# Reassigning PSUM banks, reordering the per-group PE schedule and shifting the select fill counts in the windowed GNN edge loop

A Trainium2 kernel in raw Bass, reviewed for correctness before it was run.

## The reference

~~~python
import numpy as np
import jax
import jax.numpy as jnp
def _softmax(x, axis=-1):
    return jax.nn.softmax(x, axis=axis)
def _gelu(x):
    return jax.nn.gelu(x, approximate=True)
def _silu(x):
    return jax.nn.silu(x)
def _sigmoid(x):
    return jax.nn.sigmoid(x)
def _layernorm(x, axis=-1, eps=1e-05):
    m = jnp.mean(x, axis=axis, keepdims=True)
    v = jnp.var(x, axis=axis, keepdims=True)
    return (x - m) / jnp.sqrt(v + eps)
def _scatter_add(tgt, idx, src, axis=0):
    return tgt.at[idx].add(src)
def _segment_sum(src, seg, n):
    return jax.ops.segment_sum(src, seg, n)
kernel_name = 'mk_gnn_resnorm_d1_gnn_r8_6ab0a4'
def setup_inputs(seed: int=0):
    np.random.seed(seed)
    _w = jnp.asarray
    def _rec_inputs():
        import jax
        import jax.numpy as jnp
        _gk = jax.random.key(seed)
        x = -0.0005121 + 1.001 * jax.random.normal(jax.random.fold_in(_gk, 1), (6250, 64), jnp.float32)
        src = jax.random.randint(jax.random.fold_in(_gk, 2), (200000,), 0, 6250, jnp.int32)
        dst = jax.random.randint(jax.random.fold_in(_gk, 3), (200000,), 0, 6250, jnp.int32)
        _o = jnp.argsort(dst, stable=True)
        src = src[_o]
        dst = dst[_o]
        return (x, src, dst)
    x, src, dst = _rec_inputs()
    def _L0_gnn_setup():
        import jax, jax.numpy as jnp
        import numpy as np
        N_NODES = 6250
        N_EDGES = 100000
        IN_CH = 64
        HID = 128
        OUT_CH = 64
        BN_EPS = 1e-05
        key = jax.random.key(seed)
        k = jax.random.split(key, 6)
        x = jax.random.normal(k[0], (N_NODES, IN_CH), dtype=jnp.float32)
        edge_index = jax.random.randint(k[1], (2, N_EDGES), 0, N_NODES, dtype=jnp.int64)
        gamma = jnp.ones((IN_CH,), dtype=jnp.float32)
        beta = jnp.zeros((IN_CH,), dtype=jnp.float32)
        W1 = jax.random.normal(k[2], (2 * IN_CH, HID), dtype=jnp.float32) * 0.05
        b1 = jnp.zeros((HID,), dtype=jnp.float32)
        W2 = jax.random.normal(k[3], (HID, OUT_CH), dtype=jnp.float32) * 0.05
        b2 = jnp.zeros((OUT_CH,), dtype=jnp.float32)
        return {'x': x, 'edge_index': edge_index, 'gamma': gamma, 'beta': beta, 'W1': W1, 'b1': b1, 'W2': W2, 'b2': b2}
    _L0_gnn_all = _L0_gnn_setup()
    _L0_gnn_in = {k: v for k, v in _L0_gnn_all.items() if k in ('gamma', 'beta', 'W1', 'b1', 'W2', 'b2')}
    del _L0_gnn_all
    return {'x': x, 'src': src, 'dst': dst, 'L0_gnn_gamma': _L0_gnn_in['gamma'], 'L0_gnn_beta': _L0_gnn_in['beta'], 'L0_gnn_W1': _L0_gnn_in['W1'], 'L0_gnn_b1': _L0_gnn_in['b1'], 'L0_gnn_W2': _L0_gnn_in['W2'], 'L0_gnn_b2': _L0_gnn_in['b2']}
def reference(x, src, dst, L0_gnn_gamma, L0_gnn_beta, L0_gnn_W1, L0_gnn_b1, L0_gnn_W2, L0_gnn_b2):
    import jax
    import jax.numpy as jnp
    def _L0_gnn_ref(x, edge_index, gamma, beta, W1, b1, W2, b2):
        import jax, jax.numpy as jnp
        import numpy as np
        N_NODES = 6250
        N_EDGES = 100000
        IN_CH = 64
        HID = 128
        OUT_CH = 64
        BN_EPS = 1e-05
        mean = jnp.mean(x, axis=0)
        var = jnp.mean(jnp.square(x - mean), axis=0)
        xn = (x - mean) * jax.lax.rsqrt(var + BN_EPS) * gamma + beta
        src = edge_index[0]
        dst = edge_index[1]
        xi = xn[dst]
        xj = xn[src]
        feat = jnp.concatenate([xi, xj - xi], axis=-1)
        h = jax.nn.relu(feat @ W1 + b1)
        msg = h @ W2 + b2
        agg = jax.ops.segment_max(msg, dst, num_segments=N_NODES)
        agg = jnp.where(jnp.isfinite(agg), agg, 0.0)
        return jax.nn.relu(agg)
    edge_index = jnp.stack([src, dst])
    x = _layernorm(x + _L0_gnn_ref(x, edge_index, L0_gnn_gamma, L0_gnn_beta, L0_gnn_W1, L0_gnn_b1, L0_gnn_W2, L0_gnn_b2), axis=-1)
    return x
_drawn_inputs = setup_inputs
def setup_inputs(seed=0):
    import zlib
    import numpy as np
    out = dict(_drawn_inputs(seed))
    spreads = {'L0_gnn_gamma': (1.0, 0.2),
     'L0_gnn_beta': (0.0, 0.504),
     'L0_gnn_b1': (0.0, 0.1),
     'L0_gnn_b2': (0.0, 0.1)}
    factors = {}
    for name, (base, spread) in spreads.items():
        noise = np.random.default_rng([zlib.crc32(name.encode()), seed]).standard_normal(out[name].shape)
        drawn = base * np.exp(spread * noise) if base else spread * noise
        out[name] = jnp.asarray(drawn.astype(out[name].dtype))
    for name, factor in factors.items():
        out[name] = (out[name] * factor).astype(out[name].dtype)
    return out
~~~

## The kernel before

This version failed with a data race:

~~~text
PsumBankConflict: PSUM bank conflict (core 0): PE WRITE(ps_m) and the earlier DVE READ(ps_m) both use PSUM bank 3, partitions 0-31, and nothing orders them: the earlier instruction is DVE instruction #113 and engine PE is only synchronized with DVE instructions through #112. Two engines may not access one 2048-byte PSUM bank within the same 32-partition quadrant at the same time, reads included and whether or not their bytes overlap (here partitions 0-125 on DVE and 0-63 on PE): the bank is one single-ported RAM per partition and the hardware does not arbitrate. On trn2 the NEFF runs to completion and NRT reports TRAINIUM_NC_ERROR_TYPE_PSUM_COLLISION (NRT_EXEC_COMPLETED_WITH_ERR, code 1004), a colliding read can return corrupted data and a colliding Activation or DVE write is mostly dropped; measured for every pairing of a PE write, an Activation read or write and a DVE read or write in one block, clean across quadrants and across banks. Order the two with a semaphore wait, or put them on different banks. (neuron-cc's scheduler fences such pairs, in a pass concourse does not run; Tile serializes the accesses to each PSUM bank.)
[cut]
~~~

Parts that the change does not touch are left out, as marked.

~~~python
import concourse.bass as bass
import concourse.mybir as mybir
import numpy as np
from contextlib import ExitStack
def edge_conv_program(nc, x, src, dst, gamma, beta, W1, b1, W2, b2, out):
    f32, i32, bf16 = mybir.dt.float32, mybir.dt.int32, mybir.dt.bfloat16
    ALU, ACT, AX = mybir.AluOpType, mybir.ActivationFunctionType, mybir.AxisListType
    P = 128
    N, C = x.shape
    E = src.shape[0]
    HID = W1.shape[1]
    C1 = C + 1
    TG = 4
    GE = TG * P
    WI = 2
    WE = WI * GE
    SL = 42
    NPC = 3
    SR = SL * NPC
    WB = 7
    IG = WB * WI
    ITERS = -(-E // (2 * WE * WB))
    NW = ITERS * WB
    NI = NW * WI
    S = NW * WE
    BASE = (0, E - S)
    TILES = S // P
    SB = 112
    NB = TILES // SB
    PN, TN = 125, N // 125
    XG = -(-TN // TG)
    NOH = 10
    EARLY, AHEAD = 6, 4
    BT = 2 * TN
    FILL = [(3, 0, 3, 0), (2, 2, 2, 0)] + [(2, 2, 2, 1)] * 4 + [(4, 1, 2, 1)] + [(2, 2, 2, 1)] * 6 + [(4, 1, 1, 0), (0, 1, 1, 1), (0, 1, 0, 0)]
    NS = 4
    SLOT = [p % NS for p in range(WB)]
    VISITS = [sum(SLOT[p] == s for p in range(WB)) for s in range(NS)]
    LB = NW - WB
    SELECTED = (IG // 2 - 1, IG - 1)
    GATHERED = [k for k in range(IG) if k not in SELECTED]
    NG = len(GATHERED)
    HALF = NG // 2
    ROWS = 64 + SL
    GATHERS = IG * TG * 2
    HG = HALF * TG * 2
    GATHER_CUTS = [(0, 2), (2, 4), (4, 6)]
    SCALE = -(2.0 ** 112)
    EPS = 1e-5
    FAR = 1.0e6
    GT = -(-E // P)
    ND = 8
    assert C == 64 and HID == P and S <= E < 2 * S and TILES == NB * SB and N == PN * TN and NW <= P
    assert E - S >= 1 and HG <= SB * 2 and sum(sum(f) for f in FILL) == BT and BT % NOH == 0
    keys_dram = nc.dram_tensor("keys_dram", [NW, 2 * WE], bf16, kind="Internal").ap()
    reset_dram = nc.dram_tensor("reset_dram", [NW, 2 * WE], bf16, kind="Internal").ap()
    a_dram = nc.dram_tensor("a_dram", [N + SL, NPC, HID], bf16, kind="Internal").ap()
    xp_dram = nc.dram_tensor("xp_dram", [N + SL, C], f32, kind="Internal").ap()
    ctx = ExitStack()
    with ctx:
        def sb(name, shape, dt=f32):
            return ctx.enter_context(nc.sbuf_tensor(name, shape, dt))
        def pb(name, shape, dt=f32):
            return ctx.enter_context(nc.psum_tensor(name, shape, dt))
        def sem(name):
            return ctx.enter_context(nc.semaphore(name))
# ... lines 67 to 132 left out
        msg = sb("msg", [C1, P])
        acc = sb("acc", [P, C1])
        xblk = sb("xblk", [P, C])
        cen_sq = sb("cen_sq", [P, C])
        nrm = sb("nrm", [P, 5])
        yblk = sb("yblk", [P, C])
        src_tv = src_t[:, :].rearrange("p (h b e) -> p h b e", h=2, b=NB)
        src_b = src_t[0:PN, 0:2 * GE]
        xn = late[:, 0:TN * C].rearrange("p (t c) -> p t c", c=C)
        xg = late[:, 0:2 * GE].rearrange("p (u e) -> p u e", u=2)
        onehot = late[0:SR, 2 * GE:4 * GE].bitcast(bf16).rearrange("p (u h e) -> p u h e", u=2, h=2)
        pick = late[:, 4 * GE:4 * GE + 2 * TG * 2 * SL].rearrange("p (u n s) -> p u n s", u=2, s=SL)
        node_key = late[0:PN, 4 * GE + 2 * TG * 2 * SL:].bitcast(bf16)
        a_st = oh[:, :, :].rearrange("p n e -> p (n e)")[:, 0:NS * TG * NPC * HID]\
            .rearrange("p (s t w c) -> p s t w c", s=NS, t=TG, w=NPC)
        res, cen = part[:, :], part_sq[:, :]
        xt = best[0:C, 0:N]
        xc = kb[:, :, :].rearrange("p s e -> p (s e)").bitcast(f32)[0:PN, 0:TN * C].rearrange("p (t c) -> p t c", c=C)
        src_f = rb[:, :, :].rearrange("p s e -> p (s e)").bitcast(f32)[0:SB, 0:2 * NB * P]\
            .rearrange("p (h b e) -> p h b e", h=2, b=NB)
        last_r = hid[0:NW, :, :, :].rearrange("p a h e -> p a (h e)")
        ps_x = pb("ps_x", [P, GE])
        ps_h = pb("ps_h", [HID, 2, GE])
        ps_m = pb("ps_m", [P, GE])
        ps_rows = pb("ps_rows", [P, GE])
        ps_acc = pb("ps_acc", [P, GE])
        ps_g = pb("ps_g", [P, GE])
        ps_k = pb("ps_k", [P, GE])
        acc_v = ps_acc[0:ROWS, 0:WB * C1].rearrange("p (w c) -> p w c", c=C1)
        slots_ps = ps_acc[:, WB * C1:WB * C1 + SL]
        slots_v = slots_ps.rearrange("p (a n) -> p a n", a=1).to_broadcast([P, TG * 2, SL])
        ps_xt = [ps_x, ps_rows]
        ps_a = [ps_x, ps_m, ps_rows]
        ps_order = ps_acc[0:1, 0:1]
        node_keys_ps = ps_k[0:PN, :].bitcast(bf16)
        ps_sum = ps_g[:, 0:C]
        ps_var = ps_g[:, 0:2]
        ps_bias = ps_g[:, 0:1]
        ps_slot = ps_m[0:SR, 0:1]
        ps_tail = ps_m[0:ROWS, 0:WB + 1]
        ps_src = [ps_h[:, 0, :], ps_h[:, 1, :]]
        SRC_GROUPS = [(1, 3), (3, 5), (5, NB)]
        LAST_GROUPS = [(i, h) for i in range(WI) for h in range(2)]
        consts_ready, ones_ready, zeros_ready = sem("consts_ready"), sem("ones_ready"), sem("zeros_ready")
        slots_ready, cols_ready = sem("slots_ready"), sem("cols_ready")
        x_hi, x_rest, x_mid, x_lo = sem("x_hi"), sem("x_rest"), sem("x_mid"), sem("x_lo")
        src_first, src_in, dst_in, x_in = sem("src_first"), sem("src_in"), sem("dst_in"), sem("x_in")
        win_in, par_in = sem("win_in"), sem("par_in")
        pads_ready = sem("pads_ready")
        src_f_ready, src_ps, src_ix_ready, ix_first = sem("src_f_ready"), sem("src_ps"), sem("src_ix_ready"), sem("ix_first")
        xt_ps, xt_sb = sem("xt_ps"), sem("xt_sb")
        part_ready, sum_ps, xc_ready, sq_ready, var_ps = sem("part_ready"), sem("sum_ps"), sem("xc_ready"), sem("sq_ready"), sem("var_ps")
        std_in, std_ready, fold_ready, bias_ps, weights_ready = sem("std_in"), sem("std_ready"), sem("fold_ready"), sem("bias_ps"), sem("weights_ready")
        keys_ready, reset_ready, step_ready = sem("keys_ready"), sem("reset_ready"), sem("step_ready")
        last_r_ready, last_ps, last_ready = sem("last_r_ready"), sem("last_ps"), sem("last_ready")
        order_ready, order_ps, flag_ready = sem("order_ready"), sem("order_ps"), sem("flag_ready")
        slot_ps, slot_key_ready = sem("slot_ps"), sem("slot_key_ready")
# ... lines 190 to 228 left out
        def _(sp):
# ... lines 230 to 249 left out
            sp.wait_ge(zeros_ready, 2)
            sp.dma_start(a_dram[N:N + SL, :, :].rearrange("n w c -> n (w c)"), zeros[0:SL, :]).then_inc(keys_out, 16)
            sp.dma_start(xp_dram[N:N + SL, :], zeros_f[0:SL, :]).then_inc(xp_out, 16)
            table = a_dram[0:N, :, :].rearrange("(p t) w c -> p t w c", t=TN)
            for g in range(XG):
# ... lines 255 to 264 left out
            def load_window(w, s):
                sp.dma_start(kb[0:SR, s, :], keys_dram[bass.ds(w, 1), :].to_broadcast([SR, 2 * WE])).then_inc(key_in[s], 16)
                for h in range(2):
                    first = sp.value_load(first_a[0:1, h, bass.ds(w, 1)], min_val=0, max_val=N)
# ... lines 269 to 401 left out
        def _(act):
# ... lines 403 to 421 left out
            for g in range(XG):
                t0, t1 = g * TG, min(TN, g * TG + TG)
                act.wait_ge(xt_ps, g + 1)
                act.activation(xt[:, t0 * PN:t1 * PN], ps_xt[g % 2][0:C, 0:(t1 - t0) * PN], ACT.Copy).then_inc(xt_sb, 1)
            act.wait_ge(xc_ready, 1)
            act.activation(xc, xc, ACT.Square).then_inc(sq_ready, 1)
            act.wait_ge(std_in, 1)
            act.activation(bn[:, 2:3], bn[:, 1:2], ACT.Sqrt).then_inc(std_ready, 1)
            def split_hi(g):
# ... lines 431 to 434 left out
                act.activation(a_st[0:PN, g % NS, 0:t1 - t0, 0, :],
                               ps_a[g % 3][0:PN, 0:(t1 - t0) * HID].rearrange("p (t c) -> p t c", c=HID), ACT.Copy).then_inc(a_hi, 1)
            def split_mid(g):
                t0, t1 = g * TG, min(TN, g * TG + TG)
                act.wait_ge(a_rest, g + 1)
                act.activation(a_st[0:PN, g % NS, 0:t1 - t0, 1, :],
                               ps_a[g % 3][0:PN, 0:(t1 - t0) * HID].rearrange("p (t c) -> p t c", c=HID), ACT.Copy).then_inc(a_mid, 1)
            def x_piece(g, w):
                t0, t1 = g * TG, min(TN, g * TG + TG)
# ... lines 444 to 464 left out
            act.wait_ge(ones_ready, 3)
            act.wait_ge(cols_ready, 2)
            act.wait_ge(x_lo, XG)
            act.wait_ge(flag_ready, 1)
            windowed = act.value_load(in_order[0:1, 0:1], min_val=0, max_val=1)
            with act.If(windowed == 1):
# ... lines 471 to 475 left out
                def window_onehot(it, k):
# ... lines 477 to 480 left out
                    if k >= 2:
                        act.wait_ge(hid_ps, it * (2 * IG) + 2 * (k - 1))
                    act.activation(onehot[:, k % 2, :, :],
                                   kb[0:SR, s, :].rearrange("p (h e) -> p h e", h=2)[:, :, i * GE:(i + 1) * GE],
                                   ACT.Abs, bias=minus_key[0:SR, :]).then_inc(distance, 1)
                    act.wait_ge(distance, it * IG + (k + 1))
                    act.activation(onehot[:, k % 2, :, :], onehot[:, k % 2, :, :], ACT.Relu, bias=ones[0:SR, 0:1],
                                   scale=-1.0).then_inc(onehot_ready, 1)
                def norm_square(it):
                    act.wait_ge(end_step, it * ND + 6)
                    act.activation(bias2[:, :, :], acc_v[:, :, 0:C], ACT.Square).then_inc(end_sq, 1)
                def norm_std(it):
                    act.wait_ge(end_step, it * ND + 7)
                    act.activation(norm[:, 3, :], norm[:, 2, :], ACT.Sqrt, bias=eps_col[0:ROWS, :], scale=1.0 / C).then_inc(end_std, 1)
                node_keys(32, None)
                with act.Fori(0, ITERS) as it:
                    base = it * IG
                    window_onehot(it, 0)
                    for k in range(IG + 2):
                        if k < IG:
                            act.wait_ge(x_ps, base + (k + 1))
                            if k >= 2:
                                act.wait_ge(hid_ps, base * 2 + 2 * (k - 1))
                            act.activation(xg[:, k % 2, :], ps_g[:, :] if k in SELECTED else ps_x[:, :], ACT.Copy).then_inc(x_sb, 1)
                        j = k - 2
                        if 0 <= j < IG:
                            act.wait_ge(rows_ps, base + (j + 1))
                            if j >= 2:
                                act.wait_ge(acc_ps, base + (j - 1 + IG))
                            act.activation(rows[:, j % 2, :, 0:C], ps_rows[:, :].rearrange("p (t c) -> p t c", c=C),
                                           ACT.Copy).then_inc(rows_sb, 1)
                        if k < IG:
                            for h in range(2):
                                act.wait_ge(hid_ps, base * 2 + (2 * k + h + 1))
                                if k >= 2:
                                    act.wait_ge(msg_ps, base + (k - 1))
                                act.activation(hid[:, k % 2, h, :], ps_h[:, h, :], ACT.Relu, bias=bias1[:, :]).then_inc(hid_sb, 1)
                        if k == 1:
                            norm_std(it)
                        if k + 1 < IG:
                            window_onehot(it, k + 1)
                        if k == 0:
                            norm_square(it)
                        if k == 3:
                            node_keys(it * 64 + 64, it * 2 + 1)
                        if k == 11:
                            node_keys(it * 64 + 96, it * 2 + 2)
                norm_square(ITERS)
                norm_std(ITERS)
            with act.Else():
                def edge_tile(i, first):
                    act.wait_ge(g_merged, i * P + 1)
                    act.dma_start(pair_ix[:, 0:1], src[bass.ds(first, P)].rearrange("(p a) -> p a", a=1)).then_inc(g_in, 16)
                    act.dma_start(pair_ix[:, 1:2], dst[bass.ds(first, P)].rearrange("(p a) -> p a", a=1)).then_inc(g_in, 16)
                    act.dma_start(dst_row[:, :], dst[bass.ds(first, P)].rearrange("(a e) -> a e", a=1)).then_inc(g_in, 16)
                    act.wait_ge(g_x_ps, i + 1)
                    act.activation(xg[0:C, 0, 0:2 * P], ps_x[0:C, 0:2 * P], ACT.Copy).then_inc(g_x_sb, 1)
                    act.wait_ge(g_hid_ps, i + 1)
                    act.activation(hid[:, 0, 0, 0:P], ps_h[:, 0, 0:P], ACT.Relu, bias=bias1[:, :]).then_inc(g_hid_sb, 1)
                edge_tiles(act, edge_tile)
                def node_block(b, first):
                    act.wait_ge(g_acc_ps, b + 1)
                    act.wait_ge(g_step, b * 6 + 1)
                    act.activation(acc[:, :], ps_acc[:, 0:C1], ACT.Copy).then_inc(g_acc_sb, 1)
                    act.wait_ge(g_step, b * 6 + 11)
                    act.activation(cen_sq[:, :], cen[:, :], ACT.Square, accum_out=nrm[:, 2:3]).then_inc(g_sq, 1)
# ... lines 547 to 550 left out
        def _(dve):
# ... lines 552 to 569 left out
            dve.tensor_copy(src_ix[:, 0, :, :], first_ix).then_inc(src_ix_ready, 1)
            dve.memset(rows[:, :, :, C:C1], 1.0).then_inc(ones_ready, 1)
            dve.memset(eps_col[:, :], EPS).then_inc(ones_ready, 1)
            dve.memset(runmax[:, 1, GE - 1:GE], SCALE).then_inc(ones_ready, 1)
            dve.memset(xwin[:, :, :], 0.0).then_inc(zeros_ready, 1)
            dve.sem_inc(g_merged, 1)
            dve.wait_ge(consts_ready, 5)
            dve.tensor_copy(slots_ps, slot_row[:, :]).then_inc(slots_ready, 1)
            dve.tensor_scalar(node0[:, :], part_col[:, :], -float(TN), 0.5, ALU.mult, ALU.add).then_inc(cols_ready, 1)
            chain(dve.tensor_scalar(upper[:, :], part_col[:, :], 64.0, -64.0, ALU.is_ge, ALU.mult))
            chain(dve.tensor_tensor(slot0[:, :], part_col[:, :], upper[:, :], ALU.add))
# ... lines 581 to 585 left out
            dve.scalar_tensor_tensor(xc, ps_sum[0:PN, :].rearrange("p (a c) -> p a c", a=1).to_broadcast([PN, TN, C]), -1.0 / N,
                                     xn[0:PN, :, :], ALU.mult, ALU.add).then_inc(xc_ready, 1)
            dve.wait_ge(dst_in, 96)
            chain(dve.tensor_scalar(win_key[:, :], dst_r[:, :, 1:2].rearrange("w h a -> w (h a)"), -1.0, None, ALU.add))
            chain(dve.memset(win_key[0:1, 0:1], -1.0))
            for h in range(2):
                dve.tensor_scalar(keys[:, h, :], dst_r[:, h, 1:WE + 1], win_key[:, h:h + 1], None, ALU.subtract).then_inc(keys_ready, 1)
            dve.tensor_tensor(step[:, :, :], dst_r[:, :, 1:WE + 2], dst_r[:, :, 0:WE + 1], ALU.subtract).then_inc(step_ready, 1)
            dve.wait_ge(sq_ready, 1)
            dve.tensor_reduce(part_sq[0:PN, :], xc.rearrange("p t c -> p c t"), AX.X, ALU.add).then_inc(part_ready, 1)
            dve.wait_ge(step_ready, 1)
            dve.tensor_scalar(reset[:, :, :], step[:, :, 0:WE], SCALE, None, ALU.mult).then_inc(reset_ready, 1)
            def take_src(n):
                b0, b1 = SRC_GROUPS[n]
# ... lines 600 to 605 left out
            dve.wait_ge(var_ps, 1)
            dve.tensor_scalar(bn[:, 1:2], ps_var[:, 0:1], 1.0 / N, EPS, ALU.mult, ALU.add).then_inc(std_in, 1)
            chain(dve.tensor_scalar(bn[:, 0:1], ps_var[:, 1:2], 1.0 / N, None, ALU.mult))
            dve.wait_ge(std_ready, 1)
# ... lines 610 to 615 left out
            chain(dve.tensor_scalar(w_ab[:, :], w_ab[:, :], bn[0:C, 4:5], None, ALU.mult))
            dve.tensor_scalar(w_xs[:, :], w_b[:, :], bn[:, 4:5], None, ALU.mult).then_inc(fold_ready, 1)
            def split_rest(g):
                n = (min(TN, g * TG + TG) - g * TG) * HID
# ... lines 620 to 644 left out
                x_piece(g, 1)
            take_src(2)
            dve.wait_ge(bias_ps, 1)
            dve.tensor_tensor(bias1[:, :], ps_bias, b1c[:, :], ALU.add).then_inc(weights_ready, 1)
            dve.wait_ge(win_in, 32)
            chain(dve.memset(first_a[:, 0, 0:1], 0))
            chain(dve.tensor_copy(first_f[:, :, :], first_a[:, :, :]))
            chain(dve.tensor_copy(first_o[:, :, :], first_a[:, :, :]))
            chain(dve.tensor_copy(first_o[:, 1, 0:1], first_a[:, 0, NW:NW + 1]))
            chain(dve.tensor_copy(win_pick[:, :], win_key[:, :]))
            chain(dve.tensor_scalar(win_pick[0:1, 1:2], first_f[:, 0, NW:NW + 1], -1.0, None, ALU.add))
            for h in range(2):
                chain(dve.tensor_scalar(last_r[:, h, :], dst_r[:, h, 1:WE + 1], win_pick[:, h:h + 1], None, ALU.subtract))
                dve.scalar_tensor_tensor(last_r[:, h, :], step[:, h, 1:WE + 1], 0.0, last_r[:, h, :], ALU.is_gt, ALU.mult).then_inc(last_r_ready, 1)
            chain(dve.tensor_tensor(span[:, :, :], first_f[:, :, 1:NW + 1], first_f[:, :, 0:NW], ALU.subtract))
            chain(dve.tensor_reduce(order[:, 0:1], span[:, :, :].rearrange("a h w -> a (h w)"), AX.X, ALU.max))
            chain(dve.tensor_scalar(order[:, 1:2], order[:, 0:1], -1.0, float(SL - 1), ALU.mult, ALU.add))
            chain(dve.tensor_scalar(order[:, 0:1], dst_r[0:1, 1, 0:1], -1.0, -1.0, ALU.mult, ALU.add))
            chain(dve.tensor_tensor(order[:, 2:3], order[:, 0:1], first_f[:, 0, NW:NW + 1], ALU.add))
            chain(dve.tensor_scalar(order[:, 0:1], first_f[:, 0, LB - 1:LB], -1.0, -float(SL), ALU.mult, ALU.add))
            chain(dve.tensor_tensor(order[:, 3:4], order[:, 0:1], first_f[:, 0, NW:NW + 1], ALU.add))
            chain(dve.tensor_scalar(order[:, 4:5], first_f[:, 1, LB - 1:LB], -1.0, float(N - SL), ALU.mult, ALU.add))
            dve.wait_ge(slot_ps, 1)
            dve.tensor_copy(slot_key[0:SR, :], ps_slot).then_inc(slot_key_ready, 1)
            dve.tensor_scalar(minus_key[0:SR, :], ps_slot, -1.0, None, ALU.mult).then_inc(cols_ready, 1)
            dve.wait_ge(order_ps, 1)
            chain(dve.tensor_scalar(order[:, 5:6], ps_order, -1.0, None, ALU.mult))
            chain(dve.tensor_reduce(order[:, 6:7], order[:, 1:6], AX.X, ALU.min))
            dve.tensor_scalar(in_order[:, :], order[:, 6:7], 0.0, None, ALU.is_ge).then_inc(flag_ready, 1)
            chain(dve.memset(ps_acc[:, 0:WB * C1], 0.0))
            dve.wait_ge(tail_ps, 1)
            chain(dve.tensor_scalar(tail_f[0:ROWS, :], ps_tail[:, 0:WB], slot0[0:ROWS, :], None, ALU.add))
            chain(dve.tensor_tensor(tail_far[0:ROWS, :], tail_f[0:ROWS, :], ps_tail[:, 1:WB + 1], ALU.is_ge))
            dve.scalar_tensor_tensor(tail_ix[0:ROWS, :], tail_far[0:ROWS, :], FAR, tail_f[0:ROWS, :], ALU.mult, ALU.add).then_inc(tail_ready, 1)
            dve.wait_ge(slots_ready, 1)
            dve.wait_ge(last_ready, len(LAST_GROUPS))
            dve.wait_ge(x_lo, XG)
            for s in range(NS):
                dve.wait_ge(a_out[s], 32 * len(range(s, XG, NS)))
            dve.wait_ge(flag_ready, 1)
            windowed = dve.value_load(in_order[0:1, 0:1], min_val=0, max_val=1)
            with dve.If(windowed == 1):
                def take_nodes(seg):
                    dve.wait_ge(node_key_ready, seg + 1)
                    dve.wait_ge(oh_ready, seg * TN)
                    dve.tensor_copy(ps_k[0:PN, :], node_key.bitcast(f32)).then_inc(node_ps, 1)
                    dve.wait_ge(node_ps, seg + 1)
                def node_onehot(it, n):
                    if n % TN == 0:
                        take_nodes(it * 2 + n // TN)
                    if n >= NOH:
                        dve.wait_ge(oh_used, it * BT + (n - NOH + 1))
                    dve.tensor_scalar(oh[0:PN, n % NOH, :], node_keys_ps, n % TN + 0.5, None, ALU.is_equal).then_inc(oh_ready, 1)
                def norm_sum(it, n0):
                    dve.wait_ge(acc_ps, it * IG + IG)
                    dve.tensor_tensor(bias2[:, :, :], acc_v[:, :, C:C1].to_broadcast([ROWS, WB, C]),
                                      b2b[0:ROWS, :].rearrange("p (a c) -> p a c", a=1).to_broadcast([ROWS, WB, C]),
                                      ALU.mult).then_inc(end_step, 1)
                    dve.wait_ge(end_step, n0 + 1)
                    dve.tensor_tensor(acc_v[:, :, 0:C], acc_v[:, :, 0:C], bias2[:, :, :], ALU.add).then_inc(end_step, 1)
# ... lines 705 to 710 left out
                    dve.wait_ge(end_step, n0 + 4)
                    dve.tensor_scalar(norm[:, 1, :], norm[:, 0, :], 1.0 / C, None, ALU.mult).then_inc(end_step, 1)
                    dve.wait_ge(end_step, n0 + 5)
                    dve.tensor_tensor(acc_v[:, :, 0:C], acc_v[:, :, 0:C],
# ... lines 715 to 719 left out
                def norm_scale(it, n0):
# ... lines 721 to 724 left out
                    dve.tensor_tensor(y[:, :, :], acc_v[:, :, 0:C],
                                      norm[:, 4, :].rearrange("p (w a) -> p w a", a=1).to_broadcast([ROWS, WB, C]),
                                      ALU.mult).then_inc(y_ready, 1)
                    dve.wait_ge(y_ready, it + 1)
                    dve.sem_inc(acc_free, 1)
                for n in range(EARLY + AHEAD):
                    node_onehot(0, n)
                with dve.Fori(0, ITERS) as it:
                    base = it * IG
                    n = EARLY + AHEAD
                    for k in range(IG + 2):
# ... lines 736 to 742 left out
                        if 0 <= j < IG:
                            p, i = divmod(j, WI)
                            s = SLOT[p]
                            if j >= 2:
                                dve.wait_ge(acc_ps, base + (j - 1 + IG))
                            dve.tensor_tensor(pick[:, j % 2, :, :], slots_v,
                                              last_key[:, bass.ds(base + j, 1), :, :].rearrange("p a t h -> p (a t h)")
                                              .rearrange("p (n a) -> p n a", a=1).to_broadcast([P, TG * 2, SL]),
                                              ALU.is_equal).then_inc(pick_ready, 1)
                            dve.wait_ge(msg_ps, base + (j + 1))
                            if i == 0:
                                dve.wait_ge(rst_in[s], it * (32 * VISITS[s]) + 32 * (1 + SLOT[:p].count(s)))
                            if j >= 2:
                                dve.wait_ge(rows_ps, base + (j - 1))
                            if j > 0:
                                dve.wait_ge(run_ready, base + j)
                            dve.tensor_tensor_scan(runmax[:, j % 2, :], rb[:, s, i * GE:(i + 1) * GE], ps_m[:, :],
                                                   runmax[:, (j + 1) % 2, GE - 1:GE], ALU.add, ALU.max).then_inc(run_ready, 1)
                        if k == 2:
                            norm_scale(it, it * ND)
# ... lines 763 to 770 left out
            with dve.Else():
                dve.memset(best[0:C, :], SCALE).then_inc(g_msg, 1)
                dve.memset(best[C:C1, :], 0.0).then_inc(g_msg, 1)
                dve.memset(msg[C:C1, :], 1.0).then_inc(g_msg, 1)
                def edge_tile(i, first):
                    dve.wait_ge(g_in, i * 48 + 48)
                    dve.tensor_scalar(col_row[:, :], dst_row[:, :], 1.0, None, ALU.add).then_inc(g_col, 1)
                    dve.wait_ge(g_msg_ps, i + 1)
                    dve.wait_ge(g_col, i + 1)
# ... lines 780 to 809 left out
        def _(pe):
            pe.wait_ge(consts_ready, 2)
            pe.wait_ge(src_f_ready, 1)
            for h in range(2):
                last = pe.transpose(ps_src[0][:, h * SB:(h + 1) * SB], src_f[:, h, 0, :], ident[0:SB, 0:SB])
            last.then_inc(src_ps, 1)
            pe.wait_ge(x_in, 32)
            for g in range(XG):
# ... lines 818 to 820 left out
                for t in range(t0, t1):
                    last = pe.transpose(ps_xt[g % 2][0:C, (t - t0) * PN:(t - t0 + 1) * PN], xn[0:PN, t, :], ident[0:PN, 0:PN])
                last.then_inc(xt_ps, 1)
                if g == 3:
                    pe.wait_ge(ones_ready, 1)
                    pe.wait_ge(part_ready, 1)
                    pe.matmul(ps_sum, ones[0:PN, :], part[0:PN, :], start=True, stop=True).then_inc(sum_ps, 1)
            def transpose_src(n):
                b0, b1 = SRC_GROUPS[n]
                for b in range(b0, b1):
                    for h in range(2):
                        c0 = ((b - b0) * 2 + h) * SB
                        last = pe.transpose(ps_src[(n + 1) % 2][:, c0:c0 + SB], src_f[:, h, b, :], ident[0:SB, 0:SB])
                last.then_inc(src_ps, 1)
            pe.wait_ge(src_f_ready, 2)
            transpose_src(0)
# ... lines 837 to 839 left out
            for col, of in ((0, part_sq), (1, part)):
                for h in range(2):
                    last = pe.matmul(ps_var[h * C:(h + 1) * C, col:col + 1], of[0:PN, :], ones[0:PN, 0:1], start=True, stop=True)
            last.then_inc(var_ps, 1)
            pe.wait_ge(src_ix_ready, 2)
            transpose_src(2)
# ... lines 846 to 848 left out
            for g in range(XG):
# ... lines 850 to 852 left out
                for t in range(t0, t1):
                    last = pe.matmul(ps_a[g % 3][0:PN, (t - t0) * HID:(t - t0 + 1) * HID], xt[:, t * PN:(t + 1) * PN], w_ab[:, :],
                                     start=True, stop=True)
                last.then_inc(a_ps, 1)
            pe.wait_ge(a_lo, XG)
            pe.wait_ge(consts_ready, 4)
            pe.matmul(ps_slot, slot_rep[:, :], ones[0:1, 0:1], start=True, stop=True).then_inc(slot_ps, 1)
            pe.wait_ge(src_ix_ready, 4)
            for n, (i, h) in enumerate(LAST_GROUPS):
# ... lines 862 to 864 left out
                for t in range(TG):
                    e0 = (i * TG + t) * P
                    last = pe.transpose(ps_src[n % 2][:, t * NW:(t + 1) * NW], last_r[:, h, e0:e0 + P], ident[0:NW, 0:NW])
                last.then_inc(last_ps, 1)
            pe.wait_ge(order_ready, 1)
            pe.matmul(ps_order, order_col[:, :], ones[0:NW, 0:1], start=True, stop=True).then_inc(order_ps, 1)
            pe.wait_ge(slot_key_ready, 1)
            pe.matmul(ps_tail[0:64, :], ones[0:1, 0:64], first_f[:, 0, LB:NW + 1], start=True, stop=True)
            pe.matmul(ps_tail[64:ROWS, :], ones[0:1, 0:SL], first_f[:, 1, LB:NW + 1], start=True, stop=True).then_inc(tail_ps, 1)
            pe.wait_ge(weights_ready, 1)
            pe.wait_ge(last_ready, len(LAST_GROUPS))
# ... lines 876 to 880 left out
            with pe.If(windowed == 1):
                def select(it, n):
                    t = n % TN
                    pe.wait_ge(oh_ready, it * BT + (n + 1))
                    for w in range(NPC):
                        for h in range(2):
                            last = pe.matmul(ps_g[h * C:(h + 1) * C, :], xtab[0:PN, w, t, :], oh[0:PN, n % NOH, h * GE:(h + 1) * GE],
                                             start=(t == 0 and w == 0), stop=(t == TN - 1 and w == NPC - 1))
                    last.then_inc(oh_used, 1)
                for n in range(EARLY):
                    select(0, n)
                with pe.Fori(0, ITERS) as it:
                    base = it * IG
                    n = EARLY
                    def fill(k, spot):
                        nonlocal n
                        for _ in range(FILL[k][spot]):
                            select(it, n)
                            n += 1
                    for k in range(IG + 2):
                        if k in SELECTED:
                            fill(k, 0)
                            pe.wait_ge(oh_used, it * BT + n)
                            pe.sem_inc(x_ps, 1)
                        elif k < IG:
                            slot = GATHERED.index(k)
                            if k > 0:
                                pe.wait_ge(x_sb, base + k)
                            pe.wait_ge(rows_in[slot], it * (TG * 32) + TG * 32)
                            for t in range(TG):
                                last = pe.transpose(ps_x[:, t * P:(t + 1) * P], xs[:, slot, t, :, :].rearrange("p h c -> p (h c)"), ident[:, :])
                            last.then_inc(x_ps, 1)
                            fill(k, 0)
                        j = k - 2
                        if 0 <= j < IG:
                            pe.wait_ge(run_ready, base + (j + 1))
                            if j > 0:
                                pe.wait_ge(rows_sb, base + j)
                            for t in range(TG):
                                last = pe.transpose(ps_rows[:, t * P:(t + 1) * P], runmax[:, j % 2, t * P:(t + 1) * P], ident[:, :])
                            last.then_inc(rows_ps, 1)
                        if k in SELECTED:
                            pe.wait_ge(x_sb, base + (k + 1))
                        fill(k, 1)
                        j = k - 1
                        if 0 <= j < IG:
                            pe.wait_ge(hid_sb, base * 2 + 2 * (j + 1))
                            if j > 0:
                                pe.wait_ge(run_ready, base + j)
                            for h in range(2):
                                last = pe.matmul(ps_m[h * C:(h + 1) * C, :], w2[:, :], hid[:, j % 2, h, :], start=True, stop=True)
                            last.then_inc(msg_ps, 1)
                        if k < IG:
                            p, i = divmod(k, WI)
                            s = SLOT[p]
                            pe.wait_ge(onehot_ready, base + (k + 1))
                            if i == 0:
                                pe.wait_ge(aw_in[s], it * (32 * VISITS[s]) + 32 * (1 + SLOT[:p].count(s)))
                            for h in range(2):
                                pe.matmul(ps_h[:, h, :], aw[:, s, h, :], onehot[:, k % 2, h, :], start=True, stop=False)
                            pe.wait_ge(x_sb, base + (k + 1))
                            for h in range(2):
                                pe.matmul(ps_h[:, h, :], w_xs[h * C:(h + 1) * C, :], xg[h * C:(h + 1) * C, k % 2, :],
                                          start=False, stop=True).then_inc(hid_ps, 1)
                        fill(k, 2)
                        j = k - 2
                        if 0 <= j < IG:
                            p, i = divmod(j, WI)
                            pe.wait_ge(rows_sb, base + (j + 1))
                            pe.wait_ge(pick_ready, base + (j + 1))
                            if j == 0:
                                pe.wait_ge(acc_free, it + 1)
                            for t in range(TG):
                                for h in range(2):
                                    last = pe.matmul(ps_acc[h * 64:h * 64 + SL, p * C1:(p + 1) * C1], pick[:, j % 2, t * 2 + h, :],
                                                     rows[:, j % 2, t * 2 + h, :], start=(i == 0 and t == 0),
                                                     stop=(i == WI - 1 and t == TG - 1))
                            last.then_inc(acc_ps, 1)
                        fill(k, 3)
            with pe.Else():
                def edge_tile(i, first):
# ... lines 962 to 964 left out
                    for side in range(2):
                        last = pe.transpose(ps_x[0:C, side * P:(side + 1) * P], pair[:, side, :], ident[:, :])
                    last.then_inc(g_x_ps, 1)
                    pe.wait_ge(g_x_sb, i + 1)
                    pe.matmul(ps_h[:, 0, 0:P], w_xs[0:C, :], xg[0:C, 0, 0:P], start=True, stop=False)
                    pe.matmul(ps_h[:, 0, 0:P], w_ab[:, :], xg[0:C, 0, P:2 * P], start=False, stop=True).then_inc(g_hid_ps, 1)
                    pe.wait_ge(g_hid_sb, i + 1)
                    pe.matmul(ps_m[0:C, 0:P], w2[:, :], hid[:, 0, 0, 0:P], start=True, stop=True).then_inc(g_msg_ps, 1)
                edge_tiles(pe, edge_tile)
                def node_block(b, first):
                    pe.wait_ge(g_acc_sb, b + 1)
                    pe.wait_ge(g_block, b + 1)
                    pe.transpose(ps_acc[:, 0:C1], msg[:, :], ident[0:C1, 0:C1]).then_inc(g_acc_ps, 1)
                node_blocks(pe, node_block)
_INS = ["x", "src", "dst", "L0_gnn_gamma", "L0_gnn_beta", "L0_gnn_W1", "L0_gnn_b1", "L0_gnn_W2", "L0_gnn_b2"]
def kernel(**inputs):
# ... lines 981 to 984 left out
    for name in _INS:
        a = np.ascontiguousarray(inputs[name])
        arrays[f"in_{name}"] = a
        args.append(nc.dram_tensor(f"in_{name}", a.shape, mybir.dt.from_np(a.dtype), kind="ExternalInput").ap())
    out = nc.dram_tensor("out_0", inputs["x"].shape, mybir.dt.float32, kind="ExternalOutput").ap()
# ... lines 990 to 993 left out
~~~

## The change

The revision removes the DVE read of `ps_slot` behind the reported conflict. `minus_key` is now derived from the SBUF copy `slot_key`, and the constant slot row moves out of the accumulator bank into its own bank `ps_c`. To free that bank, the row transposes of the running maximum share `ps_x` with the gathered-feature transposes, and the prelude uses `ps_k` where it used `ps_rows`. PE now issues the message matmul before the row transposes, and the select work is rebalanced with `EARLY, AHEAD = 8, 2` and a new `FILL`, so the tail of each iteration has more to do.

~~~diff
--- before.py
+++ after.py
@@ -29,11 +29,11 @@
     NB = TILES // SB
     PN, TN = 125, N // 125
     XG = -(-TN // TG)
     NOH = 10
-    EARLY, AHEAD = 6, 4
+    EARLY, AHEAD = 8, 2
     BT = 2 * TN
-    FILL = [(3, 0, 3, 0), (2, 2, 2, 0)] + [(2, 2, 2, 1)] * 4 + [(4, 1, 2, 1)] + [(2, 2, 2, 1)] * 6 + [(4, 1, 1, 0), (0, 1, 1, 1), (0, 1, 0, 0)]
+    FILL = [(3, 0, 2, 0), (2, 2, 1, 0)] + [(2, 2, 2, 1)] * 4 + [(4, 1, 2, 1)] + [(2, 2, 2, 1)] * 6 + [(4, 1, 1, 0), (1, 1, 1, 1), (0, 1, 1, 0)]
     NS = 4
     SLOT = [p % NS for p in range(WB)]
     VISITS = [sum(SLOT[p] == s for p in range(WB)) for s in range(NS)]
     LB = NW - WB
@@ -153,17 +153,17 @@
         last_r = hid[0:NW, :, :, :].rearrange("p a h e -> p a (h e)")
         ps_x = pb("ps_x", [P, GE])
         ps_h = pb("ps_h", [HID, 2, GE])
         ps_m = pb("ps_m", [P, GE])
-        ps_rows = pb("ps_rows", [P, GE])
         ps_acc = pb("ps_acc", [P, GE])
         ps_g = pb("ps_g", [P, GE])
+        ps_c = pb("ps_c", [P, GE])
         ps_k = pb("ps_k", [P, GE])
         acc_v = ps_acc[0:ROWS, 0:WB * C1].rearrange("p (w c) -> p w c", c=C1)
-        slots_ps = ps_acc[:, WB * C1:WB * C1 + SL]
+        slots_ps = ps_c[:, 0:SL]
         slots_v = slots_ps.rearrange("p (a n) -> p a n", a=1).to_broadcast([P, TG * 2, SL])
-        ps_xt = [ps_x, ps_rows]
-        ps_a = [ps_x, ps_m, ps_rows]
+        ps_xt = [ps_x, ps_k]
+        ps_a = [ps_x, ps_m, ps_k]
         ps_order = ps_acc[0:1, 0:1]
         node_keys_ps = ps_k[0:PN, :].bitcast(bf16)
         ps_sum = ps_g[:, 0:C]
         ps_var = ps_g[:, 0:2]
@@ -506,9 +506,9 @@
                         if 0 <= j < IG:
                             act.wait_ge(rows_ps, base + (j + 1))
                             if j >= 2:
                                 act.wait_ge(acc_ps, base + (j - 1 + IG))
-                            act.activation(rows[:, j % 2, :, 0:C], ps_rows[:, :].rearrange("p (t c) -> p t c", c=C),
+                            act.activation(rows[:, j % 2, :, 0:C], ps_x[:, :].rearrange("p (t c) -> p t c", c=C),
                                            ACT.Copy).then_inc(rows_sb, 1)
                         if k < IG:
                             for h in range(2):
                                 act.wait_ge(hid_ps, base * 2 + (2 * k + h + 1))
@@ -665,14 +665,15 @@
             chain(dve.tensor_tensor(order[:, 3:4], order[:, 0:1], first_f[:, 0, NW:NW + 1], ALU.add))
             chain(dve.tensor_scalar(order[:, 4:5], first_f[:, 1, LB - 1:LB], -1.0, float(N - SL), ALU.mult, ALU.add))
             dve.wait_ge(slot_ps, 1)
             dve.tensor_copy(slot_key[0:SR, :], ps_slot).then_inc(slot_key_ready, 1)
-            dve.tensor_scalar(minus_key[0:SR, :], ps_slot, -1.0, None, ALU.mult).then_inc(cols_ready, 1)
+            dve.wait_ge(slot_key_ready, 1)
+            dve.tensor_scalar(minus_key[0:SR, :], slot_key[0:SR, :], -1.0, None, ALU.mult).then_inc(cols_ready, 1)
             dve.wait_ge(order_ps, 1)
             chain(dve.tensor_scalar(order[:, 5:6], ps_order, -1.0, None, ALU.mult))
             chain(dve.tensor_reduce(order[:, 6:7], order[:, 1:6], AX.X, ALU.min))
             dve.tensor_scalar(in_order[:, :], order[:, 6:7], 0.0, None, ALU.is_ge).then_inc(flag_ready, 1)
-            chain(dve.memset(ps_acc[:, 0:WB * C1], 0.0))
+            chain(dve.memset(ps_acc[:, :], 0.0))
             dve.wait_ge(tail_ps, 1)
             chain(dve.tensor_scalar(tail_f[0:ROWS, :], ps_tail[:, 0:WB], slot0[0:ROWS, :], None, ALU.add))
             chain(dve.tensor_tensor(tail_far[0:ROWS, :], tail_f[0:ROWS, :], ps_tail[:, 1:WB + 1], ALU.is_ge))
             dve.scalar_tensor_tensor(tail_ix[0:ROWS, :], tail_far[0:ROWS, :], FAR, tail_f[0:ROWS, :], ALU.mult, ALU.add).then_inc(tail_ready, 1)
@@ -910,27 +911,27 @@
                             for t in range(TG):
                                 last = pe.transpose(ps_x[:, t * P:(t + 1) * P], xs[:, slot, t, :, :].rearrange("p h c -> p (h c)"), ident[:, :])
                             last.then_inc(x_ps, 1)
                             fill(k, 0)
-                        j = k - 2
-                        if 0 <= j < IG:
-                            pe.wait_ge(run_ready, base + (j + 1))
-                            if j > 0:
-                                pe.wait_ge(rows_sb, base + j)
-                            for t in range(TG):
-                                last = pe.transpose(ps_rows[:, t * P:(t + 1) * P], runmax[:, j % 2, t * P:(t + 1) * P], ident[:, :])
-                            last.then_inc(rows_ps, 1)
-                        if k in SELECTED:
-                            pe.wait_ge(x_sb, base + (k + 1))
-                        fill(k, 1)
                         j = k - 1
                         if 0 <= j < IG:
                             pe.wait_ge(hid_sb, base * 2 + 2 * (j + 1))
                             if j > 0:
                                 pe.wait_ge(run_ready, base + j)
                             for h in range(2):
                                 last = pe.matmul(ps_m[h * C:(h + 1) * C, :], w2[:, :], hid[:, j % 2, h, :], start=True, stop=True)
                             last.then_inc(msg_ps, 1)
+                        if k in SELECTED:
+                            pe.wait_ge(x_sb, base + (k + 1))
+                        fill(k, 1)
+                        j = k - 2
+                        if 0 <= j < IG:
+                            pe.wait_ge(run_ready, base + (j + 1))
+                            if k < IG:
+                                pe.wait_ge(x_sb, base + (k + 1))
+                            for t in range(TG):
+                                last = pe.transpose(ps_x[:, t * P:(t + 1) * P], runmax[:, j % 2, t * P:(t + 1) * P], ident[:, :])
+                            last.then_inc(rows_ps, 1)
                         if k < IG:
                             p, i = divmod(k, WI)
                             s = SLOT[p]
                             pe.wait_ge(onehot_ready, base + (k + 1))
~~~

## The check

The check is the build for the chip, then a run in the instruction-level simulator with its race detector on. The run must end, and the outputs must be finite and agree with the reference within bounds. The ways it can end:

A. it passes
B. a data race: two accesses to the same memory (SBUF, PSUM or DRAM) that nothing orders, a PSUM bank conflict among them
C. a semaphore race: a wait that different increments can meet, or an increment or clear that is not ordered with a wait and can change what the wait sees
D. deadlock or hang: instructions wait on each other for ever, whether the build finds the cycle, the simulator stops, or the run times out
E. NaN or inf turns up in an output or on the way
F. wrong values: finite, but they differ from the reference by more than the check allows
G. a read of memory that was never written or still holds another tile's data, or an access out of bounds
H. the build refuses the kernel: no space, an operand or instruction that the hardware rules do not allow, or a check of the builder such as low-precision accumulation
I. the chip stops the program with an error

## The review, before the run

Constants: IG = 14, ITERS = 14, TN = 50, BT = 100, NOH = 10, SR = 126. SELECTED is (6, 13).

**Reported conflict.** PE's `ps_tail` matmuls wait only for `slot_key_ready` 1. The single remaining DVE read of `ps_slot` is the copy that raises that semaphore. `minus_key` now reads SBUF after `dve.wait_ge(slot_key_ready, 1)`. `cols_ready` still reaches 2. Closed.

**Slot row.** It used to sit in `ps_acc`, where DVE's pick for group j could overlap PE's accumulate of j-1. The Trainium skill's PSUM page counts that as a collision even on disjoint columns. `ps_c` is touched by DVE only. The wider `memset(ps_acc[:, :])` follows the chained read of `ps_order`, so PE's write is already ordered before it. Bank count: 1+2+1+1+1+1+1 = 8, which fits.

**`ps_x`, now used twice per step.**
- Rows at step k overwrite x of step k. `if k < IG: pe.wait_ge(x_sb, base + (k + 1))` orders this against ACT's copy.
- Rows j=k-2 overwrite rows j-1. The removed `rows_sb` wait is covered, because the accumulate at step k-1 waits `rows_sb, base + (k-2)`.
- x at step k overwrites rows k-3. The same accumulate wait at step k-1 covers it.
- x at k=0 of the next trip overwrites rows 13. The accumulate at k=15 waits `rows_sb` base+14.
- At k=6 and k=13 ACT reads `ps_g` instead. The `x_sb` wait still precedes `fill(k, 1)`.

**`ps_m` and `runmax`.** Message j waits `run_ready, base + j`. For j=0 the previous trip's rows at k=15 waited for 14 scans. The scan of j waits `rows_ps` base+(j-1) before reusing its half of `runmax`. For j<2, `msg_ps` of steps 1 and 2 comes after the old row transposes. Safe.

**`ps_k`.** It replaces `ps_rows` one for one in `ps_xt` and `ps_a`. In the loop only DVE uses it. DVE's first `take_nodes` write follows the `x_lo` and `a_out` waits. The hidden split code must wait `a_mid`, as its role requires.

**`ps_h`.** The message of step k waits `hid_sb` 2k and still precedes the hidden matmul. Safe.

**Fill counts.** `FILL` sums to 5+5+28+8+42+6+4+2 = 100, over 16 rows. From 8, PE reaches 8+38+4 = 50 after `fill(6, 0)` and 100 after `fill(13, 0)`, then ends at 108 = BT + EARLY. The group starts at n=50 and n=100 therefore fall after the `x_sb` waits. DVE still leads with 10 one-hots, equal to NOH.

**Deadlock.** DVE's step-k scan needs PE only through step k-1. If the hidden code makes `sum(FILL[k])` one-hots per step, DVE needs `oh_used` up to the cumulative sum through k. That is at most 8 above the sum before k, and PE has already done that much. PE needs 8+sum+F0+F1 one-hots before the rows, and DVE supplies 10+sum+F.

The normalisation handshake at step 0 is tighter. `fill(0, 0)` takes n=8, 9, 10, so PE needs `oh_ready` 11 before the hidden matmul. Only 10 exist at that point; the old code needed 9. If DVE waited for `end_sq` ahead of its step-0 one-hots, ACT's `norm_square` (end of step 0, behind `hid_ps`) would close a cycle.

The visible split suggests otherwise. `norm_sum` waits for the previous trip's accumulates, and the variance reduce is probably a separate later phase. At step 2, `norm_scale` needs ACT step 1, hence 17 one-hots, and 20 exist.

**Shapes and numerics.** `ps_x` viewed as eight groups of 64 matches `rows[:, j % 2, :, 0:C]`. The arithmetic is unchanged, and no open accumulation group in `ps_g` or `ps_acc` shares a bank and quadrant with another start. `ps_acc` is fully zeroed before its first read in the loop.

**Least trust:** the unshown DVE order at k=0, given `AHEAD` of 2 against a first fill of 3. The loop itself was also never reached by the earlier failing run.

A 66%, B 10%, C 2%, D 12%, E 1%, F 4%, G 2%, H 2%, I 1%

Forecast: A

## The result

The version deadlocked.

~~~text
DeadlockException: Deadlock detected!
simulate(): machine quiescent with 5 timeline(s) still parked — deadlock:
  core 0 I-2591: parked on SemWait { wait: SyncWait { sync_type: semaphore, id: 158, ant_name: Some("ix_in0"), wait_mode: sem_ge_reg, wait_value: None, wait_reg: Some("Pool_tmp_2585") }, receive_overhead_ns: 8 }
  core 0 I-3332: parked on SemWait { wait: SyncWait { sync_type: semaphore, id: 193, ant_name: Some("x_ps"), wait_mode: sem_ge_reg, wait_value: None, wait_reg: Some("Activation_tmp_3327") }, receive_overhead_ns: 4 }
  core 0 I-4225: parked on SemWait { wait: SyncWait { sync_type: semaphore, id: 197, ant_name: Some("msg_ps"), wait_mode: sem_ge_reg, wait_value: None, wait_reg: Some("DVE_tmp_4221") }, receive_overhead_ns: 11 }
  core 0 I-5617: parked on SemWait { wait: SyncWait { sync_type: semaphore, id: 189, ant_name: Some("oh_used"), wait_mode: sem_ge_reg, wait_value: None, wait_reg: Some("PE_tmp_5607") }, receive_overhead_ns: 12 }
  core 0 I-6700: parked on SemWait { wait: SyncWait { sync_type: semaphore, id: 198, ant_name: Some("run_ready"), wait_mode: sem_ge_reg, wait_value: None, wait_reg: Some("SP_tmp_1406") }, receive_overhead_ns: 0 }
  Core 0: PE waits for an instruction of its own.
  The program has branches, so an instruction said to be still to come may never run.
  Core 0: PE is stuck at I-5617 (EventSemaphore, just before kernel.py:921): oh_used (Sem189) is 149 and must be >= 150. PE I-5061 (Matmult, kernel.py:888) adds 1 on each pass of its loop, and PE is stuck in that loop at I-5617; 98 more instructions would add to it.
  Core 0: DVE is stuck at I-4225 (EventSemaphore, just before kernel.py:760): msg_ps (Sem197) is 19 and must be >= 20. PE I-5143 (Matmult, kernel.py:921) adds 1 on each pass of its loop, and PE is stuck in that loop at I-5617; 13 more instructions would add to it.
  Core 0: SP is stuck at I-6700 (FusedRegOps, just before kernel.py:266): run_ready (Sem198) is 19 and must be >= 20. DVE I-3983 (TensorScalarPtr, kernel.py:760) adds 1 on each pass of its loop, and DVE is stuck in that loop at I-4225; 13 more instructions would add to it.
  Core 0: ACT is stuck at I-3332 (EventSemaphore, just before kernel.py:504): x_ps (Sem193) is 20 and must be >= 21. PE I-5050 (Matmult, kernel.py:912) adds 1 on each pass of its loop, and PE is stuck in that loop at I-5617; 13 more instructions would add to it.
  Core 0: PL is stuck at I-2591 (RegisterMove, just before kernel.py:375): ix_in0 (Sem158) is 16 and must be >= 32. SP I-1473 (DMACopy, kernel.py:296) would add 16, but comes 23 instructions after I-6700, where SP is stuck.
~~~

## The repair

A later version passed the same check. Against the failing version:

~~~diff
--- before.py
+++ after.py
@@ -905,18 +905,19 @@
                             pe.sem_inc(x_ps, 1)
                         elif k < IG:
                             slot = GATHERED.index(k)
                             if k > 0:
                                 pe.wait_ge(x_sb, base + k)
                             pe.wait_ge(rows_in[slot], it * (TG * 32) + TG * 32)
                             for t in range(TG):
                                 last = pe.transpose(ps_x[:, t * P:(t + 1) * P], xs[:, slot, t, :, :].rearrange("p h c -> p (h c)"), ident[:, :])
                             last.then_inc(x_ps, 1)
+                        if k not in SELECTED:
                             fill(k, 0)
                         j = k - 1
                         if 0 <= j < IG:
                             pe.wait_ge(hid_sb, base * 2 + 2 * (j + 1))
                             if j > 0:
                                 pe.wait_ge(run_ready, base + j)
                             for h in range(2):
                                 last = pe.matmul(ps_m[h * C:(h + 1) * C, :], w2[:, :], hid[:, j % 2, h, :], start=True, stop=True)
                             last.then_inc(msg_ps, 1)
~~~

## Why

**The fault.** `FILL` gives, for each step k and spot, how many selects PE issues. Both calls for spot 0 sit inside the branches `if k in SELECTED:` and `elif k < IG:`. With IG = 14 the loop `for k in range(IG + 2)` also runs steps 14 and 15, and there neither branch is taken. Spot 0 of rows 14 and 15 is therefore never issued.

Before the change this did no harm, because those rows were `(0, 1, 1, 1), (0, 1, 0, 0)`. The change makes row 14 `(1, 1, 1, 1)`. The table still sums to 100, so `sum(sum(f) for f in FILL) == BT` holds. The loop body issues only 99 selects.

**The arithmetic.** Before the loop, PE issues EARLY = 8 selects, so trip 0 starts with n = 8. It issues n = 8 to 106, not 8 to 107, and `oh_used` ends at 107. Trip 1 starts again at n = 8 with offset `it * BT` = 100, so it assumes 108.

Rows 0 to 5 hold 5+5+28 = 38 selects and `fill(6, 0)` adds 4. At step 6 n is 50. In trip 0 the wait `pe.wait_ge(oh_used, it * BT + n)` asks for 50 and finds 8+42 = 50. At step 13 it asks for 100 and finds 100, because the loss comes only at step 14. In trip 1, step 6, it asks for 150 and finds 107+42 = 149. That is the tool's "oh_used (Sem189) is 149 and must be >= 150".

The tool's static count agrees. One named instruction plus "98 more" is 99 adders in the loop. For `msg_ps`, `x_ps` and `run_ready` the same sum is 1 + 13 = 14 = IG.

**Who waits for whom.** The missing select belongs before the wait in PE's order, at step 14 of trip 0, and does not exist. Every remaining adder comes after the wait in PE's own stream, so PE waits for itself. The other engines follow from that:
- `x_ps` stands at 14+6 = 20. Its next increment, `pe.sem_inc(x_ps, 1)`, comes just after the wait, and ACT wants 21.
- `msg_ps` stands at 14+5 = 19. The message matmul of step 6 comes later in PE's order, and DVE's scan wants 20.
- SP wants `run_ready` 20, which that scan would give. The Pool engine wants a load that SP issues after the point where it is stuck.

**The repair.** It takes `fill(k, 0)` out of the `elif` and puts it under `if k not in SELECTED:`. For ordinary steps below 14 the call stays in the same place, after the transposes into `ps_x`. For step 14 it now issues the lost select, and for step 15 it issues none. The body then issues 100, trip 0 ends at 108, and trip 1 finds 150.

This is a cure. The skipped select was n = 107, which is t = 7 of the first selected group of trip 1. Lowering the wait would have left that group without one of its 50 table positions, so its values would be incomplete (not run). Moving the 1 from spot 0 of row 14 to spot 1 should also restore the count (not run).

**Left as it was.** Apart from the entry in spot 0 of row 14, nothing else in the change had a part in the hang. The repair leaves `EARLY, AHEAD = 8, 2`, the new `FILL`, the new bank `ps_c`, the sharing of `ps_x`, the `minus_key` change, the wider memset and the new order of messages and row transposes untouched. The version with all of them passed.

## On a chip

It would hang on a chip too: by the code, PE waits for a count that only its own later instructions could raise, and nothing else is shown to raise `oh_used`. The Trainium skill's page "Debugging Trainium Hangs" lists unsatisfiable semaphore waits among the usual causes of a kernel-level hang; no chip run is shown.

## The review in hindsight

The step that went wrong is "then ends at 108 = BT + EARLY". The sum before it, "`FILL` sums to 5+5+28+8+42+6+4+2 = 100, over 16 rows", is right for the table, but the review took every table entry as issued and added up the table in place of the calls. The printed PE loop calls `fill(k, 0)` only under `if k in SELECTED:` and `elif k < IG:`. The change puts a nonzero number in spot 0 of row 14, a step that reaches neither branch. Counting the selects that the executed calls issue gives 99, and carrying `oh_used` into trip 1 gives 149 against `it * BT + n` = 150 at step 6.

The trip 0 values 50 and 100 were right. The review did not work out the same wait for the second trip, where the shortfall shows.

Its deadlock paragraph rested on the same cumulative sums. It placed the least trust in the DVE order at k=0 with `AHEAD` of 2. The failing run went past that point in two trips, and the repaired version passed with the same value. The bank and ordering findings for `ps_x`, `ps_m`, `ps_k` and `ps_c` stand with the passing run.

## What to carry to other kernels

When a schedule table is rebalanced, check each nonzero entry against the branch that consumes it, above all in the epilogue steps of a software-pipelined loop. An assertion on the table's sum does not count the calls that are issued. Where a wait's target is built from trip number times a fixed count, compute the semaphore on the second trip from the instructions really issued, because a shortfall that comes after the last such wait of trip 0 cannot show before then.
